# Setup phase reworked: the positional-bias pipeline is reordered across Scalar and Vector, and the zero-fill of the working buffers is divided between GpSimd and Vector

A Trainium2 kernel in raw Bass, reviewed for correctness before it was run.

## The reference

~~~python
import numpy as np
import jax
import jax.numpy as jnp
def _softmax(x, axis=-1):
    return jax.nn.softmax(x, axis=axis)
def _gelu(x):
    return jax.nn.gelu(x, approximate=True)
def _silu(x):
    return jax.nn.silu(x)
def _sigmoid(x):
    return jax.nn.sigmoid(x)
def _layernorm(x, axis=-1, eps=1e-5):
    m = jnp.mean(x, axis=axis, keepdims=True)
    v = jnp.var(x, axis=axis, keepdims=True)
    return (x - m) / jnp.sqrt(v + eps)
def _scatter_add(tgt, idx, src, axis=0):
    return tgt.at[idx].add(src)
def _segment_sum(src, seg, n):
    return jax.ops.segment_sum(src, seg, n)
kernel_name = 'mk_conv_seq_d4_conv_nchw16_ccc2d2'
def setup_inputs(seed: int = 0):
    np.random.seed(seed)
    _w = jnp.asarray
    def _rec_inputs():
        import jax
        import jax.numpy as jnp
        _gk = jax.random.key(seed)
        x = -0.000125 + 0.9999 * jax.random.normal(jax.random.fold_in(_gk, 1), (32, 16, 256, 256), jnp.float32)
        return x
    x = _rec_inputs()
    def _L0_conv_setup():
        import jax, jax.numpy as jnp
        import numpy as np
        from jax import lax
        BIT_SIZE = 8
        ES_SIZE = 1
        def posit_round(x, n, es):
            two_es = 2 ** es
            max_k = n - 2
            maxpos = jnp.float32(2.0) ** (two_es * max_k)
            minpos = jnp.float32(2.0) ** (-two_es * max_k)
            sgn = jnp.sign(x)
            ax = jnp.clip(jnp.abs(x), minpos, maxpos)
            e_tot = jnp.floor(jnp.log2(ax))
            k = jnp.floor(e_tot / two_es)
            rlen = jnp.where(k >= 0, k + 2.0, -k + 1.0)
            fbits = jnp.maximum(n - 1.0 - rlen - es, 0.0)
            scale = jnp.exp2(e_tot)
            step = jnp.exp2(fbits)
            frac = jnp.round((ax / scale - 1.0) * step) / step
            q = jnp.clip((1.0 + frac) * scale, minpos, maxpos)
            return jnp.where(x == 0, jnp.zeros_like(x), sgn * q)
        def positize(x, n, es):
            return x + lax.stop_gradient(posit_round(x, n, es) - x)
        key = jax.random.key(seed)
        kx, kw, kb = jax.random.split(key, 3)
        x = jax.random.normal(kx, (32, 16, 256, 256), dtype=jnp.float32)
        fan_in = 16 * 3 * 3
        bound = 1.0 / np.sqrt(fan_in)
        W = jax.random.uniform(kw, (16, 16, 3, 3), dtype=jnp.float32, minval=-bound, maxval=bound)
        b = jax.random.uniform(kb, (16,), dtype=jnp.float32, minval=-bound, maxval=bound)
        return {'x': x, 'W': W, 'b': b}
    _L0_conv_all = _L0_conv_setup()
    _L0_conv_in = {k: v for k, v in _L0_conv_all.items() if k in ('W', 'b', )}
    del _L0_conv_all
    def _L1_conv_setup():
        import jax, jax.numpy as jnp
        import numpy as np
        def _conv2d_same(x, w, b):
            y = jax.lax.conv_general_dilated(x, w, window_strides=(1, 1), padding=((1, 1), (1, 1)), dimension_numbers=('NCHW', 'OIHW', 'NCHW'))
            return y + b[None, :, None, None]
        key = jax.random.key(seed)
        ks = jax.random.split(key, 5)
        B, C, H, W = (16, 16, 512, 512)
        K = 3
        bound = float(np.sqrt(1.0 / (C * K * K)))
        x = jax.random.normal(ks[0], (B, C, H, W), dtype=jnp.float32)
        w1 = jax.random.uniform(ks[1], (C, C, K, K), minval=-bound, maxval=bound, dtype=jnp.float32)
        b1 = jax.random.uniform(ks[2], (C,), minval=-bound, maxval=bound, dtype=jnp.float32)
        w2 = jax.random.uniform(ks[3], (C, C, K, K), minval=-bound, maxval=bound, dtype=jnp.float32)
        b2 = jax.random.uniform(ks[4], (C,), minval=-bound, maxval=bound, dtype=jnp.float32)
        return {'x': x, 'w1': w1, 'b1': b1, 'w2': w2, 'b2': b2}
    _L1_conv_all = _L1_conv_setup()
    _L1_conv_in = {k: v for k, v in _L1_conv_all.items() if k in ('w1', 'b1', 'w2', 'b2', )}
    del _L1_conv_all
    def _L2_conv_setup():
        import jax, jax.numpy as jnp
        import numpy as np
        def _conv2d_same(x, w, b):
            y = jax.lax.conv_general_dilated(x, w, window_strides=(1, 1), padding=((1, 1), (1, 1)), dimension_numbers=('NCHW', 'OIHW', 'NCHW'))
            return y + b[None, :, None, None]
        key = jax.random.key(seed)
        ks = jax.random.split(key, 5)
        B, C, H, W = (16, 16, 512, 512)
        K = 3
        bound = float(np.sqrt(1.0 / (C * K * K)))
        x = jax.random.normal(ks[0], (B, C, H, W), dtype=jnp.float32)
        w1 = jax.random.uniform(ks[1], (C, C, K, K), minval=-bound, maxval=bound, dtype=jnp.float32)
        b1 = jax.random.uniform(ks[2], (C,), minval=-bound, maxval=bound, dtype=jnp.float32)
        w2 = jax.random.uniform(ks[3], (C, C, K, K), minval=-bound, maxval=bound, dtype=jnp.float32)
        b2 = jax.random.uniform(ks[4], (C,), minval=-bound, maxval=bound, dtype=jnp.float32)
        return {'x': x, 'w1': w1, 'b1': b1, 'w2': w2, 'b2': b2}
    _L2_conv_all = _L2_conv_setup()
    _L2_conv_in = {k: v for k, v in _L2_conv_all.items() if k in ('w1', 'b1', 'w2', 'b2', )}
    del _L2_conv_all
    def _L3_conv_setup():
        import jax, jax.numpy as jnp
        import numpy as np
        EPS = 1e-06
        key = jax.random.key(seed)
        k0, k1, k2 = jax.random.split(key, 3)
        B, H, S, MW = (1, 16, 2048, 32)
        x = jax.random.normal(k0, (B, H, S, S), dtype=jnp.float32)
        W1 = jax.random.normal(k1, (1, MW), dtype=jnp.float32)
        b1 = jnp.zeros((MW,), dtype=jnp.float32)
        W2 = jax.random.normal(k2, (MW, H), dtype=jnp.float32) * (1.0 / np.sqrt(MW))
        b2 = jnp.zeros((H,), dtype=jnp.float32)
        c = jnp.float32(0.1)
        L_multiplier = jnp.float32(1.0)
        init_L = jnp.float32(512.0)
        return {'x': x, 'W1': W1, 'b1': b1, 'W2': W2, 'b2': b2, 'c': c, 'L_multiplier': L_multiplier, 'init_L': init_L}
    _L3_conv_all = _L3_conv_setup()
    _L3_conv_in = {k: v for k, v in _L3_conv_all.items() if k in ('W1', 'b1', 'W2', 'b2', 'c', 'L_multiplier', 'init_L', )}
    del _L3_conv_all
    return {
        "x": x,
        "L0_conv_W": _L0_conv_in["W"],
        "L0_conv_b": _L0_conv_in["b"],
        "L1_conv_w1": _L1_conv_in["w1"],
        "L1_conv_b1": _L1_conv_in["b1"],
        "L1_conv_w2": _L1_conv_in["w2"],
        "L1_conv_b2": _L1_conv_in["b2"],
        "L2_conv_w1": _L2_conv_in["w1"],
        "L2_conv_b1": _L2_conv_in["b1"],
        "L2_conv_w2": _L2_conv_in["w2"],
        "L2_conv_b2": _L2_conv_in["b2"],
        "L3_conv_W1": _L3_conv_in["W1"],
        "L3_conv_b1": _L3_conv_in["b1"],
        "L3_conv_W2": _L3_conv_in["W2"],
        "L3_conv_b2": _L3_conv_in["b2"],
        "L3_conv_c": _L3_conv_in["c"],
        "L3_conv_L_multiplier": _L3_conv_in["L_multiplier"],
        "L3_conv_init_L": _L3_conv_in["init_L"],
    }
def reference(x, L0_conv_W, L0_conv_b, L1_conv_w1, L1_conv_b1, L1_conv_w2, L1_conv_b2, L2_conv_w1, L2_conv_b1, L2_conv_w2, L2_conv_b2, L3_conv_W1, L3_conv_b1, L3_conv_W2, L3_conv_b2, L3_conv_c, L3_conv_L_multiplier, L3_conv_init_L):
    import jax
    import jax.numpy as jnp
    def _L0_conv_ref(x, W, b):
        import jax, jax.numpy as jnp
        import numpy as np
        from jax import lax
        BIT_SIZE = 8
        ES_SIZE = 1
        def posit_round(x, n, es):
            two_es = 2 ** es
            max_k = n - 2
            maxpos = jnp.float32(2.0) ** (two_es * max_k)
            minpos = jnp.float32(2.0) ** (-two_es * max_k)
            sgn = jnp.sign(x)
            ax = jnp.clip(jnp.abs(x), minpos, maxpos)
            e_tot = jnp.floor(jnp.log2(ax))
            k = jnp.floor(e_tot / two_es)
            rlen = jnp.where(k >= 0, k + 2.0, -k + 1.0)
            fbits = jnp.maximum(n - 1.0 - rlen - es, 0.0)
            scale = jnp.exp2(e_tot)
            step = jnp.exp2(fbits)
            frac = jnp.round((ax / scale - 1.0) * step) / step
            q = jnp.clip((1.0 + frac) * scale, minpos, maxpos)
            return jnp.where(x == 0, jnp.zeros_like(x), sgn * q)
        def positize(x, n, es):
            return x + lax.stop_gradient(posit_round(x, n, es) - x)
        xq = positize(x, BIT_SIZE, ES_SIZE)
        wq = positize(W, BIT_SIZE, ES_SIZE)
        y = lax.conv_general_dilated(xq, wq, window_strides=(1, 1), padding=[(1, 1), (1, 1)], dimension_numbers=('NCHW', 'OIHW', 'NCHW'))
        return y + b[None, :, None, None]
    def _L1_conv_ref(x, w1, b1, w2, b2):
        import jax, jax.numpy as jnp
        import numpy as np
        def _conv2d_same(x, w, b):
            y = jax.lax.conv_general_dilated(x, w, window_strides=(1, 1), padding=((1, 1), (1, 1)), dimension_numbers=('NCHW', 'OIHW', 'NCHW'))
            return y + b[None, :, None, None]
        out = _conv2d_same(x, w1, b1)
        out = jax.nn.relu(out)
        out = _conv2d_same(out, w2, b2)
        return out + x
    def _L2_conv_ref(x, w1, b1, w2, b2):
        import jax, jax.numpy as jnp
        import numpy as np
        def _conv2d_same(x, w, b):
            y = jax.lax.conv_general_dilated(x, w, window_strides=(1, 1), padding=((1, 1), (1, 1)), dimension_numbers=('NCHW', 'OIHW', 'NCHW'))
            return y + b[None, :, None, None]
        out = _conv2d_same(x, w1, b1)
        out = jax.nn.relu(out)
        out = _conv2d_same(out, w2, b2)
        return out + x
    def _L3_conv_ref(x, W1, b1, W2, b2, c, L_multiplier, init_L):
        import jax, jax.numpy as jnp
        import numpy as np
        EPS = 1e-06
        S = x.shape[-1]
        idx = jnp.arange(S)
        rel = jnp.tril(idx[:, None] - idx[None, :]).astype(jnp.float32)
        threshold = jnp.abs(L_multiplier * init_L)
        pos = jnp.maximum(rel.max(axis=-1), threshold)[:, None]
        nd = jnp.log(jnp.abs(c * rel) + 1.0) / (jnp.log(jnp.abs(c * pos) + 1.0) + EPS)
        nd = nd.astype(x.dtype)
        h = jax.nn.relu(nd[..., None] * W1[0] + b1)
        bias = jnp.einsum('qkm,mh->qkh', h, W2) + b2
        return x + bias.transpose(2, 0, 1)[None]
    def _gn(v, G=8, eps=1e-5):
        B_, C_, H_, W_ = v.shape
        g = v.reshape(B_, G, C_ // G, H_, W_)
        m = jnp.mean(g, axis=(2, 3, 4), keepdims=True)
        s = jnp.var(g, axis=(2, 3, 4), keepdims=True)
        return ((g - m) / jnp.sqrt(s + eps)).reshape(v.shape)
    def _ln_c(v, eps=1e-6):
        m = jnp.mean(v, axis=1, keepdims=True)
        s = jnp.var(v, axis=1, keepdims=True)
        return (v - m) / jnp.sqrt(s + eps)
    def _ln_t(v, eps=1e-5):
        m = jnp.mean(v, axis=-1, keepdims=True)
        s = jnp.var(v, axis=-1, keepdims=True)
        return (v - m) / jnp.sqrt(s + eps)
    def _to_tokens(v):
        B_, C_, H_, W_ = v.shape
        return v.reshape(B_, C_, H_ * W_).transpose(0, 2, 1)
    def _from_tokens(t, like):
        B_, C_, H_, W_ = like.shape
        return t.transpose(0, 2, 1).reshape(B_, C_, H_, W_)
    x = _L0_conv_ref(x, L0_conv_W, L0_conv_b)
    x = _L1_conv_ref(x, L1_conv_w1, L1_conv_b1, L1_conv_w2, L1_conv_b2)
    x = _L2_conv_ref(x, L2_conv_w1, L2_conv_b1, L2_conv_w2, L2_conv_b2)
    x = _L3_conv_ref(x, L3_conv_W1, L3_conv_b1, L3_conv_W2, L3_conv_b2, L3_conv_c, L3_conv_L_multiplier, L3_conv_init_L)
    return x
_drawn_inputs = setup_inputs
def setup_inputs(seed=0):
    import zlib
    import numpy as np
    out = dict(_drawn_inputs(seed))
    spreads = {'L3_conv_b1': (0.0, 0.1), 'L3_conv_b2': (0.0, 0.1)}
    factors = {}
    for name, (base, spread) in spreads.items():
        noise = np.random.default_rng([zlib.crc32(name.encode()), seed]).standard_normal(out[name].shape)
        drawn = base * np.exp(spread * noise) if base else spread * noise
        out[name] = jnp.asarray(drawn.astype(out[name].dtype))
    for name, factor in factors.items():
        out[name] = (out[name] * factor).astype(out[name].dtype)
    return out
~~~

## The kernel before

This version passed the check below.

~~~python
from contextlib import ExitStack
import numpy as np
import concourse.bass as bass
from concourse import mybir
ALU = mybir.AluOpType
ACT = mybir.ActivationFunctionType
F32 = mybir.dt.float32
F32R = mybir.dt.float32r
BF16 = mybir.dt.bfloat16
U16 = mybir.dt.uint16
I32 = mybir.dt.int32
P = 128
IMAGES, CH, SIDE = 32, 16, 256
BR, BC = 4, 2
HB, WB = SIDE // BR, SIDE // BC
PITCH = WB + 2
ROWS = HB + 2
UR = 6
UN = UR * PITCH
SLOT = UN + 2
UPI = ROWS // UR
BODY = 2 * UPI
TRIPS = IMAGES // 2
UNITS = IMAGES * UPI
SHIFT = [1, 1, -1, 1, -1]
LAG = [0, 2, 3, 5, 6]
AHEAD = 2
LOADED = AHEAD + 1
STEPS = UNITS + LAG[4]
NCONV = 5
PS0, PSW = 4, 170
LN_EPS = 1e-6
RING8 = list(range(7)) * 2 + list(range(8))
EROWS = 2 * UR + 1
ACT_ORDER = ["P0", "F3", "P1", "S3hef", "P2", "S2e", "F1", "S2f", "S1hef", "F0", "S0ef"]
DVE_ORDER = ["R", "P0", "S3l", "F2", "S2hl", "P1", "P2", "S1l", "P3", "S0hl"]
POOL_ORDER = ["h2", "l2", "M3", "h3", "h1", "l3", "l1", "M2", "Q", "h0", "l0", "M1", "M0"]
PAIRS = [[0, 1, 2, 3, 0], [1, 2, 3, 1, 2]]
def active(l, s):
    return s - LAG[l] < UNITS
def bank_uses(step):
    return [(l, PAIRS[step % 2][4 - l]) for l in (4, 3, 2, 1, 0)]
def previous_use(k, l, tail):
    uses = [(j, m, p) for j in (k - 2, k - 1, k) for m, p in bank_uses(j)
            if not (tail and not active(m, UNITS + j))]
    at = [i for i, (j, m, _) in enumerate(uses) if (j, m) == (k, l)][0]
    for j, m, p in reversed(uses[:at]):
        if p == uses[at][2]:
            return m, k - j
    raise AssertionError
def build_program(nc, x, w0, ws, biases, consts, mlp, scalars, out):
    with ExitStack() as ctx:
        def sb(name, shape, dt):
            return ctx.enter_context(nc.sbuf_tensor(name, shape, dt))
        def sem(name):
            return ctx.enter_context(nc.semaphore(name))
        psum = ctx.enter_context(nc.psum_tensor("psum", [P, 4, 1024], F32))
        x_in = sb("x_in", [P, UN], F32)
        q = sb("q", [P, 2, UN], BF16)
        eq = sb("eq", [P, EROWS * PITCH], BF16)
        t02 = sb("t02", [P, max(RING8) + 1, UN], F32)
        t = [t02, sb("t1", [P, 1, UN], F32), t02, sb("t3", [P, 1, UN], F32)]
        hi = [sb(f"hi{l}", [P, 2, SLOT], F32R) for l in range(4)]
        lo = [sb(f"lo{l}", [P, 2, SLOT], F32R) for l in range(4)]
        ehi = [sb(f"ehi{l}", [P, EROWS * PITCH], F32R) for l in range(4)]
        elo = [sb(f"elo{l}", [P, EROWS * PITCH], F32R) for l in range(4)]
        o = sb("o", [P, UR * WB], F32)
        bias3 = sb("bias3", [P, HB, WB], F32)
        wq = sb("wq", [P, 3, P], BF16)
        wh = [None] + [sb(f"wh{l}", [P, 3, P], F32R) for l in range(1, NCONV)]
        wl = [None] + [sb(f"wl{l}", [P, 3, P], F32R) for l in range(1, NCONV)]
        b = sb("b", [P, NCONV], F32)
        cst = sb("cst", [P, consts.shape[1]], F32)
        zeros = sb("zeros", [P, PITCH], F32)
        scratch = sb("scratch", [P, 4, 1], F32)
        spare = sb("spare", [P, 9], F32)
        mag = sb("mag", [P, UN], F32)
        big = sb("big", [P, UN], F32)
        sgn = sb("sgn", [P, UN], BF16)
        exps = sb("exps", [P, UN], U16)
        half = sb("half", [P, UN], U16)
        rnd = sb("rnd", [P, UN], BF16)
        ml = sb("ml", [P, 3], F32)
        wm = sb("wm", [P, 2, P], F32)
        scl = sb("scl", [P, 3], F32)
        norm = sb("norm", [P, 4, HB], F32)
        absc = sb("absc", [P, 2], F32)
        ramp = big[:, 0:4 * WB].bitcast(I32)
        rel = [mag[:, 0:4 * WB], t[1][:, 0, 0:4 * WB]]
        hid = [o[:, 0:4 * WB], t[3][:, 0, 0:4 * WB]]
        consts_landed = sem("consts_landed")
        x_landed = sem("x_landed")
        mag_ready = sem("mag_ready")
        sgn_ready = sem("sgn_ready")
        clipped = sem("clipped")
        exps_ready = sem("exps_ready")
        half_ready = sem("half_ready")
        dist_ready = sem("dist_ready")
        prec_ready = sem("prec_ready")
        big_ready = sem("big_ready")
        tot_ready = sem("tot_ready")
        rnd_ready = sem("rnd_ready")
        q_ready = sem("q_ready")
        conv_done = [sem(f"conv_done{l}") for l in range(NCONV)]
        read_out = [sem(f"read_out{l}") for l in range(NCONV)]
        weights_split = sem("weights_split")
        hi_ready = [sem(f"hi_ready{l}") for l in range(4)]
        lo_ready = [sem(f"lo_ready{l}") for l in range(4)]
        ehi_ready = [sem(f"ehi_ready{l}") for l in range(4)]
        elo_landed = [sem(f"elo_landed{l}") for l in range(4)]
        ehi_twice = [sem(f"ehi_twice{l}") for l in range(4)]
        elo_twice = [sem(f"elo_twice{l}") for l in range(4)]
        eq_twice = sem("eq_twice")
        eq_landed = sem("eq_landed")
        masked = [sem(f"masked{l}") for l in range(4)]
        edge_done = [sem(f"edge_done{l}") for l in range(4)]
        out_ready = sem("out_ready")
        out_stored = sem("out_stored")
        norm_step = sem("norm_step")
        ln_step = sem("ln_step")
        ramp_ready = sem("ramp_ready")
        rel_ready = sem("rel_ready")
        log_ready = sem("log_ready")
        dist_norm = sem("dist_norm")
        hid_ready = sem("hid_ready")
        bias_mm = sem("bias_mm")
        bias_ready = sem("bias_ready")
        NCONST = 16 * (5 + NCONV)
        CHUNKS = HB // 4
        def slot(l, unit):
            return RING8[unit % BODY] if l in (0, 2) else 0
        def raw(l, count):
            return bias3[:].rearrange("p r w -> p (r w)")[:, 3 * P * l:3 * P * l + count * P]
        def ps_rows(pair):
            return psum[:, pair, PS0:PS0 + UR * PSW].rearrange("p (r w) -> p r w", w=PSW)
        def t_rows(l, unit, c0, c1):
            return t[l][:, slot(l, unit), 0:UN].rearrange("p (r w) -> p r w", w=PITCH)[:, :, c0:c1]
        o_rows = o[:].rearrange("p (r w) -> p r w", w=WB)
        def cols(l):
            return (1, 1 + WB) if SHIFT[l] == -1 or l == 0 else (0, 1 + WB)
        CREDIT = 2
        def masks(l, k):
            if l in (1, 3):
                return k + 1
            return sum((j - LAG[l]) % UPI in (0, UPI - 1) for j in range(k + 1))
        def edges(l, k):
            return sum((j - LAG[l]) % UPI in (0, UPI - 1) for j in range(k + 1))
        block = ctx.enter_context(nc.Block())
        def drive(engine, step, before=None, tail=True):
            if before:
                before()
            with engine.Fori(0, TRIPS) as trip:
                for k in range(BODY):
                    step(trip, k, False)
            if tail:
                for k in range(LAG[4]):
                    step(TRIPS, k, True)
        def runs(l, k, tail):
            return not tail or active(l, UNITS + k)
        def edge_at(unit, shift):
            return UR * (unit % 2) * PITCH + (0 if shift == 1 else PITCH)
        def edge_copies(src, dst, unit, shift):
            at = edge_at(unit, shift)
            if shift == 1:
                return [(dst[0:64, at:at + UN], src[0:64, 0:UN]), (dst[64:128, at:at + UN - 1], src[0:64, 1:UN])]
            return [(dst[64:128, at:at + UN], src[64:128, 0:UN]), (dst[0:64, at + 1:at + UN], src[64:128, 0:UN - 1])]
        def twice(unit, shift):
            return unit % 2 == (0 if shift == 1 else 1)
        def twices(l, k):
            return sum(twice(j - LAG[l], SHIFT[l + 1]) for j in range(k + 1))
        @block.sync
        def _(sp):
            def load(v0, v):
                if v >= 1:
                    sp.wait_ge(sgn_ready, v0 + v + 1)
                    sp.wait_ge(mag_ready, v0 + v + 1)
                sp.dma_start(x_in[:], x[bass.ds(v0 + v, 1), :, :].rearrange("a p n -> (a p) n")
                             ).then_inc(x_landed, 16)
            def edges_of(src, dst, unit, shift, landed):
                for d, x_ in edge_copies(src, dst, unit, shift):
                    sp.dma_start(d, x_).then_inc(landed, 16)
            load(0, 0)
            sp.dma_start(raw(0, 3), w0).then_inc(consts_landed, 16)
            for dst, src in ((cst, consts), (b, biases), (ml, mlp[:, 0:3]), (scl, scalars)):
                sp.dma_start(dst[:], src).then_inc(consts_landed, 16)
            sp.dma_start(wm[:].rearrange("p a m -> p (a m)"), mlp[:, 3:]).then_inc(consts_landed, 16)
            for l in range(1, NCONV):
                sp.dma_start(raw(l, 3), ws[l - 1]).then_inc(consts_landed, 16)
            for v in range(1, LOADED):
                load(0, v)
            sp.wait_ge(eq_landed, 16 * CREDIT)
            for v in range(AHEAD):
                sp.wait_ge(q_ready, v + 2)
                edges_of(q[:, v % 2, :], eq, v, SHIFT[0], eq_landed)
            def step(trip, k, tail):
                sp.wait_ge(out_ready, trip * BODY + k + 1)
                sp.dma_start(out[bass.ds(trip * BODY + k, 1), :, :].rearrange("a p n -> (a p) n"), o[:]
                             ).then_inc(out_stored, 16)
                if not tail:
                    load(trip * BODY, k + LOADED)
                for l in (3, 2, 1, 0):
                    if l == 0 and not tail:
                        sp.wait_ge(q_ready, trip * BODY + k + AHEAD + 2)
                        edges_of(q[:, (k + AHEAD) % 2, :], eq, k + AHEAD, SHIFT[0], eq_landed)
                    if runs(l, k, tail):
                        unit, s = k - LAG[l], SHIFT[l + 1]
                        done = trip * BODY + k + 1 + CREDIT
                        sp.wait_ge(lo_ready[l], done)
                        edges_of(lo[l][:, unit % 2, :].bitcast(F32), elo[l][:].bitcast(F32), unit, s, elo_landed[l])
            drive(sp, step)
            sp.wait_ge(out_stored, 16 * (STEPS + CREDIT))
        def reads_of(l):
            if l == 0:
                return [(q, False, wq[:, dx, :], dx) for dx in (0, 1)] + [(eq, True, wq[:, 2, :], 0)]
            hi_, lo_, ehi_, elo_ = hi[l - 1], lo[l - 1], ehi[l - 1], elo[l - 1]
            return [(hi_, False, w[l][:, dx, :], dx) for dx in (0, 1) for w in (wh, wl)] + [
                (ehi_, True, wh[l][:, 2, :], 0), (ehi_, True, wl[l][:, 2, :], 0),
                (lo_, False, wh[l][:, 0, :], 0), (lo_, False, wh[l][:, 1, :], 1), (elo_, True, wh[l][:, 2, :], 0)]
        @block.tensor
        def _(pe):
            pe.wait_ge(consts_landed, NCONST)
            for c in range(CHUNKS):
                for h in range(2):
                    pe.wait_ge(hid_ready, 2 * c + h + 1)
                    if h == 0 and c >= 2:
                        pe.wait_ge(bias_ready, c - 1)
                    mm = pe.matmul(psum[:, c % 2, 0:4 * WB], wm[:, h, :], hid[h],
                                   start=(h == 0), stop=(h == 1))
                    mm.then_inc(bias_mm, 1)
            pe.wait_ge(bias_ready, CHUNKS)
            pe.wait_ge(weights_split, 2 * (NCONV - 1))
            def step(trip, k, tail):
                for l in (4, 3, 2, 1, 0):
                    if not runs(l, k, tail):
                        continue
                    pair = PAIRS[k % 2][4 - l]
                    m, ago = previous_use(k, l, tail)
                    pe.wait_ge(read_out[m], trip * BODY + k + 1 - ago + CREDIT)
                    unit = k - LAG[l]
                    s = SHIFT[l]
                    if l == 0:
                        pe.wait_ge(q_ready, trip * BODY + k + 2 + 1)
                    c0 = cols(l)[0]
                    width = WB if l == 0 or s == -1 else PITCH
                    rows = ps_rows(pair)
                    reads = reads_of(l)
                    newest = min(k, LAG[l - 1]) if tail else k
                    this = min(k - 1, LAG[l - 1]) if s == 1 and tail else k - 1 if s == 1 else k
                    order = [(i, bank) for i in range(len(reads)) for bank in range(2)]
                    if s == 1:
                        order.sort(key=lambda ib: reads[ib[0]][1] + (reads[ib[0]][1] and ib[1]))
                    for i, bank in order:
                        src, edge, wt, dx = reads[i]
                        if src is eq:
                            pe.wait_ge(eq_landed, trip * (BODY * 32) + 32 * (k + AHEAD) + 16 * CREDIT)
                            pe.wait_ge(eq_twice, trip * (BODY // 2) + (k + AHEAD + 1) // 2)
                        elif edge:
                            n = newest if s == 1 and bank == 1 else this
                            twice_n = twices(l - 1, (n if s == 1 else n - 1) - 1) + twice(-1 - LAG[l - 1], s)
                            if src is ehi[l - 1]:
                                pe.wait_ge(ehi_ready[l - 1], trip * (BODY * 2) + 2 * (n + CREDIT))
                                pe.wait_ge(ehi_twice[l - 1], trip * (BODY // 2) + twice_n + CREDIT)
                            else:
                                pe.wait_ge(elo_landed[l - 1], trip * (BODY * 32) + 16 * (2 * n + CREDIT))
                                pe.wait_ge(elo_twice[l - 1], trip * (BODY // 2) + twice_n + CREDIT)
                        elif l:
                            pe.wait_ge((hi_ready if src is hi[l - 1] else lo_ready)[l - 1], trip * BODY + this + CREDIT)
                        if True:
                            if edge:
                                off = edge_at(unit, s) + (3 * bank + s) * PITCH + c0
                                place = src
                            else:
                                place, off = src[:, unit % 2, :], 3 * bank * PITCH + c0 + s * dx
                            if off + 3 * PITCH <= place.shape[1]:
                                rhs = place[:, off:off + 3 * PITCH].rearrange("p (r w) -> p r w", w=PITCH)[
                                    :, :, 0:width]
                            else:
                                in_row = off % PITCH
                                rhs = place[:, off - in_row:off - in_row + 3 * PITCH].rearrange(
                                    "p (r w) -> p r w", w=PITCH)[:, :, in_row:in_row + width]
                            mm = pe.matmul(rows[:, 3 * bank:3 * bank + 3, 0:width], wt, rhs,
                                           start=(i == 0), stop=(i == len(reads) - 1))
                    mm.then_inc(conv_done[l], 1)
            drive(pe, step)
        def split(engine, copy, l, trip, k, parts):
            unit = k - LAG[l]
            src = t[l][:, slot(l, unit), :]
            low = lo[l][:, unit % 2, 0:UN]
            done = trip * BODY + k + 1 + CREDIT
            for n, part in enumerate(parts):
                if part in "l":
                    engine.wait_ge(hi_ready[l], done)
                elif n == 0:
                    engine.wait_ge(read_out[l], done)
                    engine.wait_ge(masked[l], trip * masks(l, BODY - 1) + masks(l, k) + CREDIT)
                if part == "h":
                    copy(hi[l][:, unit % 2, 0:UN], src).then_inc(hi_ready[l], 1)
                elif part in "ef":
                    d, x_ = edge_copies(src, ehi[l], unit, SHIFT[l + 1])["ef".index(part)]
                    copy(d, x_).then_inc(ehi_ready[l], 1)
                else:
                    engine.tensor_tensor(low, src, hi[l][:, unit % 2, 0:UN].bitcast(F32), ALU.subtract
                                         ).then_inc(lo_ready[l], 1)
        @block.scalar
        def _(act):
            def posit(v0, v, part):
                done = v0 + v + 1
                src, n = x_in[:], UN
                if part == 0:
                    act.wait_ge(x_landed, v0 * 16 + 16 * (v + 1))
                    act.wait_ge(q_ready, done)
                    act.activation(mag[:, 0:n], src, ACT.Abs, scale=2.0).then_inc(mag_ready, 1)
                elif part == 1:
                    act.activation(sgn[:, 0:n], src, ACT.Sign).then_inc(sgn_ready, 1)
                else:
                    act.wait_ge(half_ready, done + 1)
                    act.activation(half[:, 0:n], half[:, 0:n], ACT.Abs, bias=cst[:, C_MID:C_MID + 1]
                                   ).then_inc(dist_ready, 1)
            def before():
                act.wait_ge(consts_landed, NCONST)
                n = 3 * P
                act.activation(sgn[:, 0:n], raw(0, 3), ACT.Sign).then_inc(sgn_ready, 1)
                act.activation(mag[:, 0:n], raw(0, 3), ACT.Abs, scale=2.0).then_inc(mag_ready, 1)
                act.wait_ge(half_ready, 1)
                act.activation(half[:, 0:n], half[:, 0:n], ACT.Abs, bias=cst[:, C_MID:C_MID + 1]
                               ).then_inc(dist_ready, 1)
                for v in range(AHEAD):
                    for part in range(3):
                        posit(0, v, part)
                act.activation(absc[:, 0:1], scl[:, 0:1], ACT.Abs).then_inc(ln_step, 1)
                act.activation(absc[:, 1:2], scl[:, 1:2], ACT.Abs, scale=scl[:, 2:3]).then_inc(ln_step, 1)
                act.wait_ge(norm_step, 1)
                act.wait_ge(ln_step, 2)
                act.activation(norm[:, 1, :], norm[:, 0, :], ACT.Ln, scale=absc[:, 0:1], bias=cst[:, C_ONE:C_ONE + 1]
                               ).then_inc(ln_step, 1)
                for c in range(CHUNKS):
                    for h in range(2):
                        i = 2 * c + h
                        act.wait_ge(rel_ready, i + 1)
                        act.activation(rel[h], rel[h], ACT.Ln, scale=absc[:, 0:1],
                                       bias=cst[:, C_ONE:C_ONE + 1]).then_inc(log_ready, 1)
                        act.wait_ge(dist_norm, i + 1)
                        if i >= 2:
                            act.wait_ge(bias_mm, i - 1)
                        act.activation(hid[h], rel[h], ACT.Relu, scale=ml[:, 0:1], bias=ml[:, 1:2]
                                       ).then_inc(hid_ready, 1)
            def evacuate(l, trip, k):
                unit = k - LAG[l]
                c0, c1 = cols(l)
                act.wait_ge(conv_done[l], trip * BODY + k + 1)
                if l == 0:
                    act.wait_ge(read_out[4], trip * BODY + k + CREDIT)
                src = ps_rows(PAIRS[k % 2][4 - l])[:, :, 0:c1 - c0]
                act.activation(t_rows(l, unit, c0, c1), src, ACT.Identity if l == 0 else ACT.Relu,
                               bias=b[:, l:l + 1], scale=0.25 if l == 0 else 1.0).then_inc(read_out[l], 1)
            def copy(dst, src):
                return act.activation(dst, src, ACT.Copy)
            def step(trip, k, tail):
                for task in ACT_ORDER:
                    kind, n = task[0], int(task[1])
                    if kind == "P":
                        if not tail:
                            posit(trip * BODY, k + AHEAD, n)
                    elif runs(n, k, tail):
                        if kind == "F":
                            evacuate(n, trip, k)
                        else:
                            split(act, copy, n, trip, k, task[2:])
            drive(act, step, before)
        @block.vector
        def _(dve):
            def posit(n, dst, done):
                for part in range(4):
                    posit_part(part, n, dst, done)
            def posit_part(part, n, dst, done, step=None):
                if part == 3:
                    posit_round(n, dst, done, step)
                else:
                    (posit_exponent, posit_precision, posit_add)[part](n, dst, done)
            def posit_exponent(n, dst, done):
                dve.wait_ge(mag_ready, done + 1)
                dve.tensor_scalar(mag[:, 0:n], mag[:, 0:n], 2.0 ** -11, 2.0 ** 13, ALU.max, ALU.min
                                  ).then_inc(clipped, 1)
                dve.wait_ge(clipped, done + 1)
                high = mag[:].bitcast(U16).rearrange("p (n e) -> p n e", e=2)[:, 0:n, 1]
                dve.tensor_scalar(exps[:, 0:n], high, 0x7F80, None, ALU.bitwise_and).then_inc(exps_ready, 1)
                dve.wait_ge(exps_ready, done + 1)
                dve.tensor_scalar(half[:, 0:n], exps[:, 0:n], 1, 0x3F80, ALU.logical_shift_right,
                                  ALU.bitwise_and).then_inc(half_ready, 1)
            def posit_precision(n, dst, done):
                dve.wait_ge(dist_ready, done + 1)
                dve.tensor_scalar(half[:, 0:n], half[:, 0:n], 145.5 * 128, 150.0 * 128, ALU.add, ALU.min
                                  ).then_inc(prec_ready, 1)
                dve.wait_ge(prec_ready, done + 1)
                dve.scalar_tensor_tensor(big[:, 0:n], half[:, 0:n].bitcast(BF16), 1.0, exps[:, 0:n].bitcast(BF16),
                                         ALU.add, ALU.mult).then_inc(big_ready, 1)
            def posit_add(n, dst, done):
                dve.wait_ge(big_ready, done + 1)
                dve.tensor_tensor(mag[:, 0:n], mag[:, 0:n], big[:, 0:n], ALU.add).then_inc(tot_ready, 1)
            def posit_round(n, dst, done, step=None):
                dve.wait_ge(tot_ready, done + 1)
                dve.tensor_tensor(rnd[:, 0:n], mag[:, 0:n], big[:, 0:n], ALU.subtract).then_inc(rnd_ready, 1)
                dve.wait_ge(rnd_ready, done + 1)
                dve.wait_ge(sgn_ready, done + 1)
                if step is not None:
                    dve.wait_ge(conv_done[0], step + 1)
                dve.tensor_tensor(dst, rnd[:, 0:n], sgn[:, 0:n], ALU.mult).then_inc(q_ready, 1)
            def before():
                dve.wait_ge(consts_landed, NCONST)
                posit(3 * P, wq[:].rearrange("p a m -> p (a m)"), 0)
                for v in range(AHEAD):
                    posit(UN, q[:, v % 2, :], v + 1)
                for l in range(1, NCONV):
                    both = raw(l, 3).rearrange("p (a m) -> p a m", m=P)
                    dve.tensor_copy(wh[l][:], both).then_inc(weights_split, 1)
                    dve.wait_ge(weights_split, 2 * l - 1)
                    dve.tensor_tensor(wl[l][:], both[:, 0:3, :], wh[l][:, 0:3, :].bitcast(F32), ALU.subtract
                                      ).then_inc(weights_split, 1)
                dve.memset(eq[:], 0.0).then_inc(eq_landed, 16 * CREDIT)
                dve.wait_ge(ln_step, 2)
                dve.tensor_scalar(norm[:, 0, :], cst[:, C_ROW:C_ROW + HB], absc[:, 1:2], None, ALU.max
                                  ).then_inc(norm_step, 1)
                dve.wait_ge(ln_step, 3)
                dve.tensor_scalar(norm[:, 2, :], norm[:, 1, :], LN_EPS, None, ALU.add).then_inc(norm_step, 1)
                dve.wait_ge(norm_step, 2)
                dve.reciprocal(norm[:, 3, :], norm[:, 2, :]).then_inc(norm_step, 1)
                dve.wait_ge(norm_step, 3)
                dve.wait_ge(ramp_ready, 1)
                def distance(c):
                    for h in range(2):
                        if c >= 1:
                            dve.wait_ge(hid_ready, 2 * (c - 1) + h + 1)
                        base = cst[:, C_REL + 2 * c + h:C_REL + 2 * c + h + 1]
                        dve.tensor_scalar(rel[h], ramp, base, 0.0, ALU.add, ALU.max
                                          ).then_inc(rel_ready, 1)
                        dve.wait_ge(log_ready, 2 * c + h + 1)
                        for r in range(4):
                            m = dve.tensor_scalar(rel[h][:, r * WB:(r + 1) * WB], rel[h][:, r * WB:(r + 1) * WB],
                                                  norm[:, 3, 4 * c + r:4 * c + r + 1], None, ALU.mult)
                        m.then_inc(dist_norm, 1)
                for c in range(CHUNKS):
                    distance(c)
                    dve.wait_ge(bias_mm, 2 * c + 2)
                    dve.tensor_scalar(bias3[:, 4 * c:4 * c + 4, :], psum[:, c % 2, 0:4 * WB].rearrange(
                        "p (r w) -> p r w", w=WB), ml[:, 2:3], None, ALU.add).then_inc(bias_ready, 1)
                dve.wait_ge(bias_ready, CHUNKS)
                for l in range(4):
                    if l != 2:
                        dve.memset(t[l][:], 0.0).then_inc(read_out[l], CREDIT)
                    dve.memset(hi[l][:].bitcast(F32), 0.0).then_inc(hi_ready[l], CREDIT)
                    dve.memset(lo[l][:].bitcast(F32), 0.0).then_inc(lo_ready[l], CREDIT)
                    dve.memset(ehi[l][:].bitcast(F32), 0.0).then_inc(ehi_ready[l], 2 * CREDIT)
                    dve.memset(elo[l][:].bitcast(F32), 0.0).then_inc(elo_landed[l], 16 * CREDIT)
                    dve.memset(spare[:, l:l + 1], 0.0).then_inc(ehi_twice[l], CREDIT)
                    dve.memset(spare[:, 5 + l:6 + l], 0.0).then_inc(elo_twice[l], CREDIT)
                dve.memset(spare[:, 4:5], 0.0).then_inc(read_out[2], CREDIT)
                dve.memset(zeros[:], 0.0).then_inc(read_out[4], CREDIT)
                dve.memset(o[:], 0.0).then_inc(out_stored, 16 * CREDIT)
                for l in range(NCONV):
                    dve.wait_ge(read_out[l], CREDIT)
                for l in range(4):
                    dve.wait_ge(hi_ready[l], CREDIT)
                    dve.wait_ge(lo_ready[l], CREDIT)
                    dve.wait_ge(ehi_ready[l], 2 * CREDIT)
                dve.wait_ge(weights_split, 2 * (NCONV - 1))
                dve.wait_ge(out_stored, 16 * CREDIT)
                dve.wait_ge(bias_ready, CHUNKS)
            def residual(trip, k):
                unit = k - LAG[2]
                dve.wait_ge(conv_done[2], trip * BODY + k + 1)
                dve.scalar_tensor_tensor(t_rows(2, unit, 1, 1 + WB), ps_rows(PAIRS[k % 2][2])[:, :, 0:WB],
                                         b[:, 2:3], t_rows(0, unit, 1, 1 + WB), ALU.add, ALU.add
                                         ).then_inc(read_out[2], 1)
            def result(trip, k):
                unit = k - LAG[4]
                dve.wait_ge(conv_done[4], trip * BODY + k + 1)
                dve.wait_ge(out_stored, trip * (BODY * 16) + 16 * (k + CREDIT))
                dve.scalar_tensor_tensor(o_rows, ps_rows(PAIRS[k % 2][0])[:, :, 0:WB], b[:, 4:5],
                                         t_rows(2, unit, 1, 1 + WB), ALU.add, ALU.add).then_inc(read_out[4], 1)
                ui = unit % UPI
                r0, r1 = (1 if ui == 0 else 0), (UR - 1 if ui == UPI - 1 else UR)
                g = UR * ui - 1
                dve.wait_ge(read_out[4], trip * BODY + k + 1 + CREDIT)
                dve.tensor_tensor(o_rows[:, r0:r1, :], o_rows[:, r0:r1, :], bias3[:, g + r0:g + r1, :],
                                  ALU.add).then_inc(out_ready, 1)
            def copy(dst, src):
                return dve.tensor_copy(dst, src)
            def step(trip, k, tail):
                where, done = q[:, (k + AHEAD) % 2, :], trip * BODY + k + AHEAD + 1
                for task in DVE_ORDER:
                    kind, n = task[0], int((task + "0")[1])
                    if kind == "R":
                        result(trip, k)
                    elif kind == "P":
                        if not tail:
                            posit_part(n, UN, where, done, trip * BODY + k)
                    elif runs(n, k, tail):
                        if kind == "F":
                            residual(trip, k)
                        else:
                            split(dve, copy, n, trip, k, task[2:])
            drive(dve, step, before)
        @block.gpsimd
        def _(pool):
            def before():
                pool.wait_ge(q_ready, AHEAD + 1)
                pool.iota(ramp, pattern=[[BR, 4], [-BC, WB]], base=0, channel_multiplier=0).then_inc(ramp_ready, 1)
                pool.wait_ge(consts_landed, NCONST)
                pool.wait_ge(read_out[4], CREDIT)
                for l in range(4):
                    pool.wait_ge(read_out[l], CREDIT)
                    pool.tensor_tensor(scratch[:, l, :], zeros[:, 0:1], zeros[:, 0:1], ALU.mult).then_inc(masked[l], CREDIT)
                pool.wait_ge(eq_landed, 16 * (2 * AHEAD + CREDIT))
                for v in range(0, AHEAD, 2):
                    row_twice(eq, v, SHIFT[0]).then_inc(eq_twice, 1)
            def mask(l, trip, k):
                    unit = k - LAG[l]
                    ui = unit % UPI
                    rows = t_rows(l, unit, 0, PITCH)
                    if l in (0, 2):
                        if ui in (0, UPI - 1):
                            r = 0 if ui == 0 else UR - 1
                            pool.wait_ge(read_out[l], trip * BODY + k + 1 + CREDIT)
                            pool.tensor_tensor(rows[:, r, :], zeros[:], zeros[:], ALU.mult).then_inc(masked[l], 1)
                    else:
                        pool.wait_ge(read_out[l], trip * BODY + k + 1 + CREDIT)
                        edge = rows[:, :, 0:WB + 1:WB]
                        mask = cst[:, C_EDGE:C_EDGE + 2 * UR].rearrange("p (r e) -> p r e", e=2)
                        first = pool.tensor_tensor(edge, edge, mask, ALU.mult)
                        if ui == 0:
                            first.then_inc(edge_done[l], 1)
                            pool.wait_ge(edge_done[l], trip * 4 + edges(l, k))
                            pool.tensor_tensor(rows[:, 0, :], rows[:, 0, :], cst[:, C_TOP:C_TOP + PITCH], ALU.mult).then_inc(masked[l], 1)
                        elif ui == UPI - 1:
                            first.then_inc(edge_done[l], 1)
                            pool.wait_ge(edge_done[l], trip * 4 + edges(l, k))
                            pool.tensor_tensor(rows[:, UR - 2, :], rows[:, UR - 2, :], cst[:, C_BOTTOM:C_BOTTOM + PITCH],
                                               ALU.mult).then_inc(masked[l], 1)
                        else:
                            first.then_inc(masked[l], 1)
            def row_twice(src, unit, shift):
                at, to = (0, 2 * UR) if shift == 1 else (2 * UR, 0)
                row = src[:, at * PITCH:(at + 1) * PITCH]
                other = src[:, to * PITCH:(to + 1) * PITCH]
                if src is eq:
                    return pool.tensor_tensor(other, row, zeros[:].bitcast(BF16)[:, 0:PITCH], ALU.add)
                return pool.tensor_tensor(other, row.bitcast(F32), zeros[:], ALU.add)
            def twice_hi(l, trip, k):
                if twice(k - LAG[l], SHIFT[l + 1]):
                    pool.wait_ge(ehi_ready[l], trip * (2 * BODY) + 2 * (k + 1 + CREDIT))
                    row_twice(ehi[l], k - LAG[l], SHIFT[l + 1]).then_inc(ehi_twice[l], 1)
            def twice_lo(l, trip, k):
                if twice(k - LAG[l], SHIFT[l + 1]):
                    pool.wait_ge(elo_landed[l], trip * (32 * BODY) + 16 * (2 * (k + 1) + CREDIT))
                    row_twice(elo[l], k - LAG[l], SHIFT[l + 1]).then_inc(elo_twice[l], 1)
            def twice_q(trip, v):
                if twice(v, SHIFT[0]):
                    pool.wait_ge(eq_landed, trip * (32 * BODY) + 16 * (2 * (v + 1) + CREDIT))
                    row_twice(eq, v, SHIFT[0]).then_inc(eq_twice, 1)
            def step(trip, k, tail):
                for task in POOL_ORDER:
                    kind, l = task[0], int((task + "0")[1])
                    if kind == "Q":
                        if not tail:
                            twice_q(trip, k - 1 + AHEAD)
                    elif kind == "M":
                        if runs(l, k, tail):
                            mask(l, trip, k)
                    elif runs(l, k - 1, tail):
                        {"h": twice_hi, "l": twice_lo}[kind](l, trip, k - 1)
            drive(pool, step, before)
C_MID, C_ONE, C_EDGE = 0, 1, 2
C_ROW = C_EDGE + 2 * UR
C_REL = C_ROW + HB
C_TOP = C_REL + 2 * (HB // 4)
C_BOTTOM = C_TOP + PITCH
C_END = C_BOTTOM + PITCH
def constants():
    c = np.zeros((P, C_END), np.float32)
    c[:, C_MID] = -63.5 * 128
    c[:, C_ONE] = 1.0
    p = np.arange(P)
    r, par = p // 32, p % 32 // 16
    for row in range(UR):
        c[:, C_EDGE + 2 * row] = par == 1
        c[:, C_EDGE + 2 * row + 1] = par == 0
    for g in range(HB):
        c[:, C_ROW + g] = BR * g + r
    c[:, C_TOP:C_TOP + PITCH] = (r == 3)[:, None]
    c[:, C_BOTTOM:C_BOTTOM + PITCH] = (r < 3)[:, None]
    for n in range(HB // 4):
        for h in range(2):
            c[:, C_REL + 2 * n + h] = 16 * n + r - h
    return c
def banded(w, shift):
    m = np.zeros((4, P, P), w.dtype)
    base = 0 if shift == 1 else 2
    for read in range(4):
        dy, dx = shift * (read // 2), shift * (read % 2)
        for r in range(BR):
            for c in range(BC):
                for r2 in range(BR):
                    for c2 in range(BC):
                        ky = BR * dy + r - r2 + base
                        kx = BC * dx + c - c2 + base
                        if 0 <= ky < 3 and 0 <= kx < 3:
                            i, j = (r * BC + c) * CH, (r2 * BC + c2) * CH
                            m[read, i:i + CH, j:j + CH] = w[:, :, ky, kx].T
    return m
def with_edges(m, shift):
    e = np.zeros_like(m[0])
    if shift == 1:
        e[0:64], e[64:128] = m[2][0:64], m[3][0:64]
    else:
        e[64:128], e[0:64] = m[2][64:128], m[3][64:128]
    return np.stack([m[0], m[1], e])
def flat(m):
    return np.ascontiguousarray(m.transpose(1, 0, 2)).reshape(P, -1)
def kernel(**inputs):
    import concourse.bacc as bacc
    from concourse.bass_utils import run_bass_kernel_spmd
    a = {n: np.ascontiguousarray(v) for n, v in inputs.items()}
    f = np.float32
    x = a["x"]
    padded = np.zeros((IMAGES, CH, BR * (ROWS - 1), BC * (PITCH - 1)), x.dtype)
    padded[:, :, 1:1 + SIDE, 1:1 + SIDE] = x
    blocks = padded.reshape(IMAGES, CH, ROWS - 1, BR, PITCH - 1, BC).transpose(3, 5, 1, 0, 2, 4)
    stream = np.zeros((P, IMAGES, ROWS, PITCH), x.dtype)
    stream[:, :, 1:, 1:] = blocks.reshape(P, IMAGES, ROWS - 1, PITCH - 1)
    xs = np.zeros((UNITS + LOADED, P, UN), x.dtype)
    xs[:UNITS] = stream.reshape(P, UNITS, UN).transpose(1, 0, 2)
    names = ["L0_conv_b", "L1_conv_b1", "L1_conv_b2", "L2_conv_b1", "L2_conv_b2"]
    biases = np.stack([np.tile(a[n], BR * BC) for n in names], axis=1)
    weights = ["L0_conv_W", "L1_conv_w1", "L1_conv_w2", "L2_conv_w1", "L2_conv_w2"]
    wb = [banded(a[n], s) for n, s in zip(weights, SHIFT)]
    wb = [flat(with_edges(m, s)) for m, s in zip(wb, SHIFT)]
    hidden = a["L3_conv_W1"].shape[1]
    mlp = np.zeros((P, 3 + 2 * P), x.dtype)
    mlp[:, 0] = np.tile(a["L3_conv_W1"][0], BR)
    mlp[:, 1] = np.tile(a["L3_conv_b1"], BR)
    mlp[:, 2] = np.tile(a["L3_conv_b2"], BR * BC)
    for h in range(2):
        for r in range(BR):
            at = 3 + h * P + (r * BC + h) * CH
            mlp[r * hidden:(r + 1) * hidden, at:at + CH] = a["L3_conv_W2"]
    scalars = np.stack([np.broadcast_to(a[n], (P,)) for n in
                        ("L3_conv_c", "L3_conv_L_multiplier", "L3_conv_init_L")], axis=1)
    arrays = {"in_x": xs, "in_w0": wb[0], "in_b": np.ascontiguousarray(biases), "in_const": constants(),
              "in_mlp": mlp, "in_scalars": np.ascontiguousarray(scalars)}
    for l in range(1, NCONV):
        arrays[f"in_w{l}"] = wb[l]
    nc = bacc.Bacc("TRN2", target_bir_lowering=False, num_devices=1)
    aps = {n: nc.dram_tensor(n, v.shape, mybir.dt.from_np(v.dtype), kind="ExternalInput").ap()
           for n, v in arrays.items()}
    out = nc.dram_tensor("out", (STEPS, P, UR * WB), F32, kind="ExternalOutput").ap()
    build_program(nc, aps["in_x"], aps["in_w0"], [aps[f"in_w{l}"] for l in range(1, NCONV)], aps["in_b"],
                  aps["in_const"], aps["in_mlp"], aps["in_scalars"], out)
    got = run_bass_kernel_spmd(nc, [arrays], core_ids=[0]).results[0]["out"]
    y = got[LAG[4]:].reshape(IMAGES, UPI, P, UR, WB).transpose(0, 2, 1, 3, 4).reshape(IMAGES, P, ROWS, WB)
    y = y[:, :, 1:1 + HB, :].reshape(IMAGES, BR, BC, CH, HB, WB).transpose(0, 3, 4, 1, 5, 2)
    return np.ascontiguousarray(y).reshape(IMAGES, CH, SIDE, SIDE)
~~~

## The change

The change shortens the work done before the main loop. The bias computation now issues both distance tiles and both logarithms of a chunk before normalizing, and adds `b2` for chunk c-1 while chunk c's logarithms run. The large zero fills of `t02`, `hi`, `lo`, `ehi` and `elo` move to GpSimd, which would otherwise be idle and can run them alongside the bias computation. Vector then waits for those fills and writes `zeros` last, so that `read_out[4]` still signals that setup is complete.

~~~diff
--- before.py
+++ after.py
@@ -334,12 +334,13 @@
                 act.activation(norm[:, 1, :], norm[:, 0, :], ACT.Ln, scale=absc[:, 0:1], bias=cst[:, C_ONE:C_ONE + 1]
                                ).then_inc(ln_step, 1)
                 for c in range(CHUNKS):
                     for h in range(2):
-                        i = 2 * c + h
-                        act.wait_ge(rel_ready, i + 1)
+                        act.wait_ge(rel_ready, 2 * c + h + 1)
                         act.activation(rel[h], rel[h], ACT.Ln, scale=absc[:, 0:1],
                                        bias=cst[:, C_ONE:C_ONE + 1]).then_inc(log_ready, 1)
+                    for h in range(2):
+                        i = 2 * c + h
                         act.wait_ge(dist_norm, i + 1)
                         if i >= 2:
                             act.wait_ge(bias_mm, i - 1)
                         act.activation(hid[h], rel[h], ACT.Relu, scale=ml[:, 0:1], bias=ml[:, 1:2]
@@ -425,44 +426,48 @@
                 dve.wait_ge(norm_step, 2)
                 dve.reciprocal(norm[:, 3, :], norm[:, 2, :]).then_inc(norm_step, 1)
                 dve.wait_ge(norm_step, 3)
                 dve.wait_ge(ramp_ready, 1)
-                def distance(c):
+                def distances(c):
                     for h in range(2):
                         if c >= 1:
                             dve.wait_ge(hid_ready, 2 * (c - 1) + h + 1)
                         base = cst[:, C_REL + 2 * c + h:C_REL + 2 * c + h + 1]
-                        dve.tensor_scalar(rel[h], ramp, base, 0.0, ALU.add, ALU.max
-                                          ).then_inc(rel_ready, 1)
+                        dve.tensor_scalar(rel[h], ramp, base, 0.0, ALU.add, ALU.max).then_inc(rel_ready, 1)
+                def normalize(c):
+                    for h in range(2):
                         dve.wait_ge(log_ready, 2 * c + h + 1)
                         for r in range(4):
                             m = dve.tensor_scalar(rel[h][:, r * WB:(r + 1) * WB], rel[h][:, r * WB:(r + 1) * WB],
                                                   norm[:, 3, 4 * c + r:4 * c + r + 1], None, ALU.mult)
                         m.then_inc(dist_norm, 1)
-                for c in range(CHUNKS):
-                    distance(c)
+                def add_b2(c):
                     dve.wait_ge(bias_mm, 2 * c + 2)
                     dve.tensor_scalar(bias3[:, 4 * c:4 * c + 4, :], psum[:, c % 2, 0:4 * WB].rearrange(
                         "p (r w) -> p r w", w=WB), ml[:, 2:3], None, ALU.add).then_inc(bias_ready, 1)
+                for c in range(CHUNKS):
+                    distances(c)
+                    if c >= 1:
+                        add_b2(c - 1)
+                    normalize(c)
+                add_b2(CHUNKS - 1)
                 dve.wait_ge(bias_ready, CHUNKS)
                 for l in range(4):
-                    if l != 2:
+                    if l in (1, 3):
                         dve.memset(t[l][:], 0.0).then_inc(read_out[l], CREDIT)
-                    dve.memset(hi[l][:].bitcast(F32), 0.0).then_inc(hi_ready[l], CREDIT)
-                    dve.memset(lo[l][:].bitcast(F32), 0.0).then_inc(lo_ready[l], CREDIT)
-                    dve.memset(ehi[l][:].bitcast(F32), 0.0).then_inc(ehi_ready[l], 2 * CREDIT)
-                    dve.memset(elo[l][:].bitcast(F32), 0.0).then_inc(elo_landed[l], 16 * CREDIT)
                     dve.memset(spare[:, l:l + 1], 0.0).then_inc(ehi_twice[l], CREDIT)
                     dve.memset(spare[:, 5 + l:6 + l], 0.0).then_inc(elo_twice[l], CREDIT)
                 dve.memset(spare[:, 4:5], 0.0).then_inc(read_out[2], CREDIT)
-                dve.memset(zeros[:], 0.0).then_inc(read_out[4], CREDIT)
                 dve.memset(o[:], 0.0).then_inc(out_stored, 16 * CREDIT)
-                for l in range(NCONV):
-                    dve.wait_ge(read_out[l], CREDIT)
+                dve.wait_ge(read_out[0], CREDIT)
                 for l in range(4):
+                    dve.wait_ge(elo_landed[l], 16 * CREDIT)
                     dve.wait_ge(hi_ready[l], CREDIT)
                     dve.wait_ge(lo_ready[l], CREDIT)
                     dve.wait_ge(ehi_ready[l], 2 * CREDIT)
+                dve.memset(zeros[:], 0.0).then_inc(read_out[4], CREDIT)
+                for l in range(NCONV):
+                    dve.wait_ge(read_out[l], CREDIT)
                 dve.wait_ge(weights_split, 2 * (NCONV - 1))
                 dve.wait_ge(out_stored, 16 * CREDIT)
                 dve.wait_ge(bias_ready, CHUNKS)
             def residual(trip, k):
@@ -504,8 +509,14 @@
         def _(pool):
             def before():
                 pool.wait_ge(q_ready, AHEAD + 1)
                 pool.iota(ramp, pattern=[[BR, 4], [-BC, WB]], base=0, channel_multiplier=0).then_inc(ramp_ready, 1)
+                pool.memset(t02[:], 0.0).then_inc(read_out[0], CREDIT)
+                for l in range(4):
+                    pool.memset(hi[l][:].bitcast(F32), 0.0).then_inc(hi_ready[l], CREDIT)
+                    pool.memset(lo[l][:].bitcast(F32), 0.0).then_inc(lo_ready[l], CREDIT)
+                    pool.memset(ehi[l][:].bitcast(F32), 0.0).then_inc(ehi_ready[l], 2 * CREDIT)
+                    pool.memset(elo[l][:].bitcast(F32), 0.0).then_inc(elo_landed[l], 16 * CREDIT)
                 pool.wait_ge(consts_landed, NCONST)
                 pool.wait_ge(read_out[4], CREDIT)
                 for l in range(4):
                     pool.wait_ge(read_out[l], CREDIT)
~~~

## The check

The check is the build for the chip, then a run in the instruction-level simulator with its race detector on. The run must end, and the outputs must be finite and agree with the reference within bounds. The ways it can end:

A. it passes
B. a data race: two accesses to the same memory (SBUF, PSUM or DRAM) that nothing orders, a PSUM bank conflict among them
C. a semaphore race: a wait that different increments can meet, or an increment or clear that is not ordered with a wait and can change what the wait sees
D. deadlock or hang: instructions wait on each other for ever, whether the build finds the cycle, the simulator stops, or the run times out
E. NaN or inf turns up in an output or on the way
F. wrong values: finite, but they differ from the reference by more than the check allows
G. a read of memory that was never written or still holds another tile's data, or an access out of bounds
H. the build refuses the kernel: no space, an operand or instruction that the hardware rules do not allow, or a check of the builder such as low-precision accumulation
I. the chip stops the program with an error

## The review, before the run

**Fills against consumers (highest risk).** Vector used to do every fill, so its program order hid some dependencies. Each is re-derived below.

- `t02`: `pool.memset(t02[:], 0.0).then_inc(read_out[0], CREDIT)`. Vector waits `read_out[0]` ≥ 2 before the `zeros` fill that raises `read_out[4]`. Scalar's first write to `t02` (`F0`) waits `read_out[4]` ≥ 2, so it follows the fill. Vector's `residual` and `result` follow Vector's own wait.
- `hi`, `ehi` written by Scalar or Vector: `split` waits `masked[l]` ≥ 2 or more. GpSimd raises `masked` only after `pool.wait_ge(read_out[4], CREDIT)`, and Vector raises that only after waiting on all sixteen fills.
- `lo` and the DMAs into `elo`: Vector writes `lo` after its own waits. SP waits `lo_ready` ≥ 3, which needs that Vector write, and Vector had already waited `elo_landed` ≥ 32.
- `zeros` is read only by GpSimd, after `read_out[4]` ≥ 2.
- `t[1]` and `t[3]` are still filled by Vector. PE layer 4 waits `ehi_twice[3]` ≥ 2 and layer 3 waits `read_out[1]` ≥ 2, both before any `conv_done` that lets Scalar write those tiles.

**Least trusted place: PE's `elo` reads at trip 0, k=0.** For the `SHIFT` 1 layers (1 and 3), bank 0 has n = -1. The wait on `elo_landed` is then 16·(2·(-1)+2) = 0, which is no wait. Previously `elo_twice` ≥ 2 implied the fill, because Vector did both in order. Now Vector may raise `elo_twice` before GpSimd finishes `elo`.

- Layer 3: `twice(-4, 1)` is true, so PE needs `elo_twice[2]` ≥ 3. The third count is GpSimd's `row_twice(elo[2])` at task `l2`, which waits `elo_landed[2]` ≥ 32. It is ordered.
- Layer 1: `twice(-1, 1)` is false, so PE needs only `elo_twice[0]` ≥ 2, which says nothing about `elo[0]`. However, PE runs layers 4, 3, 2, 1, 0, and layer 3 has already waited for GpSimd's third count on `ehi_twice[2]` and `elo_twice[2]`. GpSimd issues those after `read_out[4]`, which follows Vector's wait on `elo_landed[0]`. The chain closes transitively.
- Layers 2 and 4 have n = 0 and wait `elo_landed` ≥ 32 directly.
- The `hi`, `lo` and `ehi` waits at n = -1 are 1, 1 and 2. Each needs GpSimd's increment.

**Semaphores with two incrementers.** `read_out[0]`, `hi_ready`, `lo_ready`, `ehi_ready` and `elo_landed` get GpSimd's credit first. Every later increment follows it through `read_out[4]`, `masked` or Vector's own waits. No low wait can be met by a competing increment.

**Early `read_out[0]`.** PE's first use of pair 0 waits only `read_out[0]` ≥ 1, which may now be met long before the bias phase ends. PE has already waited `bias_ready` ≥ 16, so the setup reads of PSUM are finished.

**Bias pipeline.**
- `distances(c)` overwrites `rel[h]` after `hid_ready` ≥ 2(c-1)+h+1, so the Relu read is done.
- Scalar's Ln waits `rel_ready` 2c+h+1, and `normalize` waits `log_ready` 2c+h+1.
- Relu waits `dist_norm` i+1 and `bias_mm` i-1, which protects `hid[h]`.
- `add_b2(c-1)` waits `bias_mm` ≥ 2c. PE's chunk c+1 reuses that PSUM slot after `bias_ready` ≥ c. Slots 0 and 1 start 4 KiB apart, so the banks differ.
- No cycle: `add_b2(0)` needs matmuls 1 and 2, which need `normalize(0)`, already issued. PE chunk 2 needs `bias_ready` 1, issued in iteration 1. The last chunk is drained by `add_b2(CHUNKS - 1)`.

**GpSimd and Vector cycle.** The iota precedes the fills, so `ramp_ready` is not held back. GpSimd blocks on `read_out[4]` only after issuing all its fills.

**Aliases.** `rel` and `hid` use `mag`, `t[1]`, `o` and `t[3]`; `ramp` uses `big`. GpSimd fills none of these. Vector clears `t[1]`, `t[3]` and `o` after `bias_ready` ≥ 16.

**Build and numerics.** The GpSimd fills are SBUF memsets with the same F32 bitcasts as before. The arithmetic is unchanged, and every buffer filled before is still filled.

Chances: A 91, B 4, C 1.5, D 1, E 0.5, F 0.5, G 0.5, H 0.5, I 0.5.

Forecast: A

## The result

The version failed with a data race.

~~~text
RaceCondition: Single-core race (core 0)
WRITE(mag) without proper synchronization with prior op READ(mag) which is Activation instruction #75, but this WRITE is only synchronized with Activation instructions through #74.
Prior Instruction I-5974 : ACT Activation wait:S[bias_mm]>=29 out=[dt.float32@o_set:[[768, 128], [1, 512]]] in=[dt.float32@mag_set:[[780, 128], [1, 512]], dt.float32@ml_set+1:[[3, 128], [1, 1]], dt.float32@ml_set:[[3, 128], [1, 1]], 0] func=ActivationFunctionType.Relu  update:S[hid_ready]++1
Current Instruction I-5993 : ACT Activation wait:S[q_ready]>=R[Activation_tmp_5990] out=[dt.float32@mag_set:[[780, 128], [1, 780]]] in=[dt.float32@x_in_set:[[780, 128], [1, 780]], 0, 2, 0] func=ActivationFunctionType.Abs  update:S[mag_ready]++1
~~~

## The repair

A later version passed the same check. Against the failing version:

~~~diff
--- before.py
+++ after.py
@@ -345,6 +345,7 @@
                             act.wait_ge(bias_mm, i - 1)
                         act.activation(hid[h], rel[h], ACT.Relu, scale=ml[:, 0:1], bias=ml[:, 1:2]
                                        ).then_inc(hid_ready, 1)
+                act.wait_ge(hid_ready, 2 * CHUNKS)
             def evacuate(l, trip, k):
                 unit = k - LAG[l]
                 c0, c1 = cols(l)
~~~

## Why

**The shared buffer.** `rel = [mag[:, 0:4 * WB], t[1][:, 0, 0:4 * WB]]` makes the first distance tile the front 512 columns of `mag`. In the bias phase Scalar's Relu reads it. In the main loop Scalar's own `posit` part 0 overwrites all 780 columns: `act.activation(mag[:, 0:n], src, ACT.Abs, scale=2.0)`. `P0` is the first entry of `ACT_ORDER`, so at trip 0, k=0 this Abs comes directly after the bias phase in Scalar's program.

**Identifying the instructions.** Scalar issues 12 activations before the chunk loop: 3 for the weights, 6 for the three `posit` parts of two units, 2 for `absc` and 1 for `norm`. Each of the 16 chunks adds four. In the failing version, chunk 15 is therefore Ln h0 = #73, Ln h1 = #74, Relu h0 = #75, Relu h1 = #76. The printed `bias_mm` wait of 29 agrees: `i - 1` = 29 gives i = 30, which is c = 15, h = 0. The unprotected read is Relu h0 of the last chunk.

**What the Abs can infer.** Its own waits are `x_landed` ≥ 48 and `q_ready` ≥ 3. Both come from work that does not depend on the bias phase. The newest information about Scalar's own completions comes from the `dist_norm` ≥ 32 wait in front of #76. Vector raises that count only after `dve.wait_ge(log_ready, 2 * c + h + 1)` reaches 32, which is completion of Ln h1, #74. Hence "only synchronized with Activation instructions through #74", one short of the read.

**Why the earlier version passed.** It interleaved the two halves: Ln h0 = #73, Relu h0 = #74, Ln h1 = #75, Relu h1 = #76. The same `dist_norm` ≥ 32 then proved completion through #75, and Relu h0 lay before it. That protection was a side effect of the order. Splitting the Scalar loop into two `for h` loops moved Relu h0 behind Ln h1 and removed it.

Earlier chunks are safe, because `distances(c)` waits for `hid_ready` before rewriting `rel[h]`. No `distances` follows chunk 15. Relu h1 reads `t[1]` and writes `t[3]`. Vector clears both only after `bias_ready` ≥ 16, which needs all 32 counts of `bias_mm` and so all 32 of `hid_ready`. Scalar's next task after the Abs is `F3`. It waits on `conv_done[3]`, which follows PE's `bias_ready` wait, so only this one Abs is exposed.

**The repair.** `act.wait_ge(hid_ready, 2 * CHUNKS)` makes Scalar wait for 32. Only the Relu activations increment `hid_ready`, two per chunk, so 32 means #76 has completed and #75 before it. This orders the read before the Abs rather than silencing the report. It is the only line in the repair.

The GpSimd fills, the moved `zeros` fill and the delayed `add_b2` are untouched by the repair, and that version passes, so they are not part of this fault. A wait for 31 would cover `mag` alone by the same arithmetic (not run).

## On a chip

Harm on a chip looks unlikely, though nothing shown measures it. The Trainium skill's ScalarE page says back-to-back activations overlap by only about 93 ns, and the 512-column Relu #76 lies between the read and the overwrite. The same-engine stale data that the skill pages measure between two Vector or two GpSimd instructions comes from reads after writes, not from a write after a read as here.

## The review in hindsight

The review forecast a pass and gave B only 4. The step that fell short is the Aliases paragraph, whose sentences are true but stop too early: "GpSimd fills none of these. Vector clears `t[1]`, `t[3]` and `o` after `bias_ready` ≥ 16." It listed `mag` as an alias, then checked the aliases only against the fills. It never asked who writes `mag` next, which is Scalar's `P0` in the main loop.

The Bias pipeline step "`distances(c)` overwrites `rel[h]` after `hid_ready` ≥ 2(c-1)+h+1, so the Relu read is done" is right for each chunk that has a successor. Chunk 15 has none, and the exit from the loop was not examined for `mag`. The review does not mention the order between Scalar's last read of `mag` and Scalar's own `P0`.

Two things in the code would have shown it. The Abs waits only for `x_landed` and `q_ready`, neither of which depends on any Relu. The diff also moves Relu h0 behind Ln h1, so the newest proof of Scalar's own completions, the `dist_norm` 32 wait, no longer covers it.

The tracing of the fills, including the `elo` chain through layer 3, was not contradicted: the later version kept those lines and passed.

## What to carry to other kernels

When instructions on one engine are reordered, recount what each later wait proves about that engine's own earlier instructions; an ordering may have held only because one instruction happened to precede another that was waited for. Here the race detector did not accept Scalar's program order as ordering a read before a later write. For a setup buffer that aliases a main-loop buffer, follow the last iteration's final read to the first main-loop write, since the in-loop reuse wait has no successor there.
